# A change to a kernel

A Trainium2 kernel in raw Bass. Each change is traced through the code before it is run; then its result is given, and at the end why.

## The inputs

From the reference program:

~~~python
kernel_name = 'mk_perceiver_d1_seqx_r4_b5f8c8'
~~~

The reference program's inputs, by name, type and shape:

~~~text
x: float32 [64, 32, 256]
ctx_768: float32 [64, 257, 192]
L0_xattn_Wq: float32 [256, 256]
L0_xattn_bq: float32 [256]
L0_xattn_Wk: float32 [192, 256]
L0_xattn_bk: float32 [256]
L0_xattn_Wv: float32 [192, 256]
L0_xattn_bv: float32 [256]
L0_xattn_Wo: float32 [256, 256]
L0_xattn_bo: float32 [256]
L0_attn_W: float32 [256, 256]
L0_attn_proj: float32 [256]
L0_attn_concat_w: float32 [256, 512]
L0_attn_concat_b: float32 [256]
L0_ffn_Wg: float32 [8, 256]
L0_ffn_W1: float32 [8, 1024, 256]
L0_ffn_b1: float32 [8, 1024]
L0_ffn_Wo: float32 [256, 512]
L0_ffn_bo: float32 [256]
~~~

## The kernel

This version passes the check below. Parts that the changes do not touch are left out, as marked.

~~~python
from contextlib import ExitStack
import numpy as np
import concourse.bass as bass
from concourse import mybir
ALU = mybir.AluOpType
ACT = mybir.ActivationFunctionType
AX = mybir.AxisListType
F32 = mybir.dt.float32
F32R = mybir.dt.float32r
F16 = mybir.dt.float16
# ... lines 11 to 16 stand in the diff
EPS = 1e-5
# ... lines 18 to 24 stand in the diff
C_ID = 0
C_GM = 128
C_OM = 132
# ... lines 28 to 37 left out
C_END = 659
def constants():
# ... lines 40 to 44 left out
    c[:, C_R:C_R + 32] = p[:, None] % 32 == np.arange(32)
    c[:, C_MN:C_MN + 64] = np.where(np.arange(64) < (p % 64)[:, None], 0.0, NEG)
    c[:, C_M01] = (p % 64) >= 2
    c[:, C_M01 + 1] = (p % 64) < 2
    c[:, C_IOTA:C_IOTA + 8] = np.arange(8)
    c[:, C_U:C_U + 128] = p[:, None] < np.arange(128)
    c[:, C_I128:C_I128 + 128] = np.arange(128)
    c[:, C_ONE:C_ONE + 128] = 1.0
    c[:, C_PE] = np.where(p % 32 < 8, p % 32, -1)
# ... lines 54 to 65 stand in the diff
        def put(name, shape, dt=F32):
            size = 2 if dt == F16 else 4
            for n in shape[1:]:
                size *= n
            size = -(-size // 32) * 32
            at, end = top[0]
            assert at + size <= end, (name, at + size - end)
            top[0][0] += size
            return nc.alloc_sbuf_tensor_at(name, shape, dt, offset=at)
        area(0, 27)
        cst = put("cst", [128, C_END])
        xb = put("xb", [128, NTILE, C])
        bcol = put("bcol", [128, 8])
        bcc = put("bcc", [128, 3, C])
# ... lines 80 to 95 left out
        OT = put("OT", [128, 2, NT])
        area(123, 139)
        Wo = put("Wo", [128, 2, C])
        WaR = put("WaR", [128, 2, 2, C], F32R)
        WcR = put("WcR", [128, 2, 2, 2 * C], F32R)
        ident = cst[:, C_ID:C_ID + 128]
        s_c = sem("s_c")
        s_w = sem("s_w")
        s_w3 = sem("s_w3")
# ... lines 105 to 112 left out
        s_t0 = sem("s_t0")
# ... lines 114 to 120 stand in the diff
        s_hi = sem("s_hi")
# ... lines 122 to 131 stand in the diff
        s_xbb = sem("s_xbb")
        s_ws = sem("s_ws")
# ... lines 134 to 204 stand in the diff
            return [WcR[:, w, n - 1, :] for w in range(2)]
        with nc.Block() as block:
            @block.sync
            def _(sp):
                def load_x(g):
                    sp.dma_start(xa[:, 4 * g:4 * g + 4, :],
# ... lines 211 to 213 left out
                sp.dma_start(cst[:, :], d["cst"]).then_inc(s_c, 16)
                sp.dma_start(Wq[:, :, :], d["Wq"].rearrange("(k p) n -> p k n", p=128)).then_inc(s_c, 16)
                sp.dma_start(bcol[:, :], d["bcol"]).then_inc(s_c, 16)
                for i, w in enumerate(("Wk", "Wv")):
                    o = i * C
                    sp.dma_start(wA[:, 0, o:o + C], d[w][0:128, :]).then_inc(s_w, 16)
                    sp.dma_start(wA[0:64, 1, o:o + C], d[w][128:192, :]).then_inc(s_w, 16)
                    sp.dma_start(wA[64:128, 1, o:o + C], d[w][128:192, :]).then_inc(s_w, 16)
                def load_ctx(j):
# ... lines 223 to 225 left out
                    src = d["ctxT"]
                    sp.dma_start(cx[:, j % 2, 0, :, :], src[2 * j:2 * j + 2, 0:128, :].rearrange("b p n -> p b n")).then_inc(s, 16)
                    for h in range(2):
                        sp.dma_start(cx[64 * h:64 * h + 64, j % 2, 1, :, :],
                                     src[2 * j:2 * j + 2, 128:192, :].rearrange("b p n -> p b n")).then_inc(s, 16)
                load_ctx(0)
                sp.dma_start(c256[:, 0, :], d["c256"][0:128, :]).then_inc(s_w3, 16)
# ... lines 233 to 263 stand in the diff
                                     d["aW"].rearrange("(k p) n -> p k n", p=128)).then_inc(s_w2, 16)
                        sp.dma_start(wA[:, 1, :], d["cwT"][0:128].rearrange("p k n -> p (k n)")).then_inc(s_w2, 16)
                        sp.dma_start(WgT[:, :, :], d["WgT"].rearrange("(k p) n -> p k n", p=128)).then_inc(s_w2, 16)
                    if j == 10:
                        sp.wait_ge(s_wsd, 4)
                        sp.dma_start(wA[:, 0, :], d["cwT"][128:256].rearrange("p k n -> p (k n)")).then_inc(s_ws, 16)
# ... lines 270 to 273 left out
            @block.gpsimd
# ... lines 275 to 285 stand in the diff
                    if c == 0:
                        g.wait_ge(s_ep, 2)
                    g.tensor_tensor(rs[:, k], mv[:, k, 1], epw[:, 0, k], ALU.add).then_inc(s_ep, 1)
# ... lines 289 to 291 left out
                def wlow(n, h):
# ... lines 293 to 295 left out
                    g.tensor_tensor(lo[:, c], wA[:, n % 2, c], hi[:, c].bitcast(F32), ALU.subtract).then_inc(s_wsd, 1)
                    g.wait_ge(s_wsd, 2 * n + h + 1)
                rstd(0)
                def split(j, n):
                    b = j % 2
                    if n == 0:
                        g.wait_ge(s_cx[b], 48 * (j // 2 + 1))
                        g.wait_ge(s_v, 2 * (j - 1))
# ... lines 304 to 310 stand in the diff
                                        ).then_inc(s_lo, 1)
                    else:
                        g.wait_ge(s_lo, 2 * j + 1)
                        g.tensor_tensor(hA[64:128, b, 1, :, :], cx[64:128, b, 1, :, :],
                                        hA[64:128, b, 1, :, :].bitcast(F32), ALU.subtract).then_inc(s_lo, 1)
# ... lines 316 to 353 stand in the diff
                        m = (10, 12, 14, 16, 30, 32).index(i)
                        wlow(m // 2, m % 2)
                    if i == 47:
                        g.wait_ge(s_xb, 32)
                        g.wait_ge(s_basee, 1)
                    if 47 <= i < 47 + NTILE:
                        m = i - 47
                        g.tensor_tensor(xb[:, m, :], xb[:, m, :], base[:, :], ALU.add).then_inc(s_xbb, 1)
                        g.wait_ge(s_xbb, m + 1)
            @block.vector
            def _(v):
                def stats(c):
                    v.wait_ge(s_x[c], 16)
                    for n in range(4 * c, 4 * c + 4):
                        v.bn_stats(st[:, n, :], xa[:, n, :]).then_inc(s_st, 1)
# ... lines 369 to 371 left out
                def xnorm(c):
                    v.wait_ge(s_mv, 4 * c + 4)
                    v.wait_ge(s_rs, c + 1)
                    for n in range(4 * c, 4 * c + 4):
                        v.tensor_scalar(xa[:, n, :], xa[:, n, :], mv[:, n, 0:1], rs[:, n:n + 1],
                                        ALU.subtract, ALU.mult).then_inc(s_xn, 1)
# ... lines 378 to 402 stand in the diff
                v.wait_ge(s_c, 48)
                v.tensor_copy(wH[:, :, :], wA[:, :, :]).then_inc(s_wh, 1)
                v.wait_ge(s_wh, 1)
# ... lines 406 to 496 stand in the diff
                            stats(c)
                        if i % 16 == 4:
# ... lines 499 to 507 stand in the diff
                    for k in range(2):
# ... lines 509 to 515 stand in the diff
                    for n in range(2):
# ... lines 517 to 572 stand in the diff
                        a.wait_ge([s_w2, s_w2, s_ws][n], [48, 48, 16][n])
                        a.activation(whalves(n)[0], wA[:, n % 2, :], ACT.Copy).then_inc(s_wsh, 1)
# ... lines 575 to 596 stand in the diff
                    hi0, hi1 = hA[:, b, 0, bi, :], hA[:, b, 1, bi, :]
# ... lines 598 to 725 stand in the diff
        xTl = put("xTl", [128, 2, 512], F32R)
        hp = put("hp", [128, 2, 512])
        xn = put("xn", [128, 4, C])
        area(155, 207.75)
# ... lines 730 to 787 left out
        uses = [(("y", 0, h), u_x, h + 1) for h in range(2)]
# ... lines 789 to 808 left out
        def bank(*key):
# ... lines 810 to 832 left out
        with nc.Block() as block:
            @block.sync
            def _(sp):
# ... lines 836 to 848 left out
            def _(t):
# ... lines 850 to 852 left out
                def take(*key):
                    n = place[key]
                    if n >= 8:
                        _, s, val = uses[n - 8]
                        t.wait_ge(s, val)
                    return B[n % 8]
# ... lines 859 to 950 left out
            def _(v):
# ... lines 952 to 993 left out
                def first(k):
# ... lines 995 to 1097 left out
            def _(g):
# ... lines 1099 to 1125 left out
            def _(a):
# ... lines 1127 to 1203 left out
        gg = put("gg", [128, 2, 512])
# ... lines 1205 to 1255 left out
        with nc.Block() as block:
            @block.sync
            def _(sp):
# ... lines 1259 to 1272 left out
            def _(g):
# ... lines 1274 to 1325 left out
            def _(v):
# ... lines 1327 to 1405 left out
            def _(a):
# ... lines 1407 to 1426 left out
            def _(t):
# ... lines 1428 to 1432 left out
                t.matmul(B[0][:, 128:136], cst[:, C_ONE:C_ONE + 128], cum[:, NTILE, :], start=True, stop=True,
                         skip_group_check=True).then_inc(r_p, 1)
# ... lines 1435 to 1476 left out
                for j in range(NTILE):
# ... lines 1478 to 1482 left out
                    for m in range(4):
                        mm = t.matmul(B[4 + j % 4][:, 0:C], zT[:, j % 2, 128 * m:128 * m + 128], WoT[:, m, :],
                                      start=(m == 0), stop=(m == 3))
                    mm.then_inc(c_o, 1)
def bcast(ap, n):
    return bass.AP(tensor=ap.tensor, offset=ap.offset, ap=[[0, n]] + list(ap.ap))
def kernel(**inputs):
    import concourse.bacc as bacc
    from concourse.bass_utils import run_bass_kernel_spmd
# ... lines 1492 to 1497 stand in the diff
        "cst": constants(),
# ... lines 1499 to 1508 stand in the diff
        "cwT": a["L0_attn_concat_w"].T.reshape(2, 256, 256).transpose(1, 0, 2),
# ... lines 1510 to 1514 left out
# ... lines 1515 to 1521 stand in the diff
    r = run_bass_kernel_spmd(nc, [{"in_" + k: v for k, v in arrays.items()}], core_ids=[0])
    return r.results[0]["out"]
~~~

## The check

Each version is built for the chip and then run in the instruction-level simulator with its race detector on. The run must end, and the outputs must be finite and agree with the reference within bounds. A version can fail by a data race, a semaphore race, a deadlock, NaN or inf, wrong values, a read of memory that it has not written, or a refusal by the build. The simulator fills memory that was never written with NaN and refuses most reads of bytes that still belong to an earlier tile.

## Change 1, to the kernel above

~~~diff
--- before.py
+++ after.py
@@ -11,6 +11,7 @@
 I32 = mybir.dt.int32
 T, NQ, C, CK, NK = 64, 32, 256, 192, 257
 NKP = 258
+VC = 33
 NT = T * NQ
 NTILE = NT // 128
 CLAMP = 10000.0
@@ -18,7 +19,6 @@
 NEG = float(np.finfo(np.float32).min)
 E, HF = 8, 512
 NPAIR = T // 2
-CH = 2
 NS = 39
 BASE = 16512
 KB = 1024
@@ -54,12 +54,25 @@
     c[:, C_TH:C_TH + 16] = 128.0 * np.arange(16)
     c[:, C_TOK:C_TOK + 16] = 128 * np.arange(16) + p[:, None]
     return c
+def head_rows():
+    p = np.arange(128)
+    r = np.zeros((128, 2, 2, NQ), np.float32)
+    for hh in range(2):
+        for half in range(2):
+            r[:, hh, half, :] = (((p // 64 == half) & ((p // 32) % 2 == hh))[:, None]
+                                 & (p[:, None] % 32 == np.arange(NQ)))
+    return r.reshape(128, 2, 2 * NQ)
+def head_order():
+    g, half, hh, dd = np.meshgrid(np.arange(4), np.arange(2), np.arange(2), np.arange(16), indexing="ij")
+    return (g * 64 + half * 32 + hh * 16 + dd).transpose(1, 2, 0, 3).reshape(-1)
 def build(nc, d, out, vx_d, y_d, g_d):
     ctx = ExitStack()
     with ctx:
         def sem(name):
             return ctx.enter_context(nc.semaphore(name))
-        B = [ctx.enter_context(nc.psum_tensor(f"bank{i}", [128, 512], F32)) for i in range(8)]
+        S4 = ctx.enter_context(nc.psum_tensor("scores", [128, 4, 512], F32))
+        B = [S4[:, i, :] for i in range(4)]
+        B += [ctx.enter_context(nc.psum_tensor(f"bank{i}", [128, 512], F32)) for i in range(4, 8)]
         top = [0]
         def area(start, end):
             top[0] = [BASE + int(start * KB), BASE + int(end * KB)]
@@ -114,7 +127,6 @@
         s_t0e = sem("s_t0e")
         s_q = sem("s_q")
         s_qe = sem("s_qe")
-        s_bd = sem("s_bd")
         s_wh = sem("s_wh")
         s_wl = sem("s_wl")
         s_cx = [sem("s_cx0"), sem("s_cx1")]
@@ -122,10 +134,8 @@
         s_lo = sem("s_lo")
         s_vx = sem("s_vx")
         s_vxe = sem("s_vxe")
-        s_vz = sem("s_vz")
         s_vd = sem("s_vd")
-        s_vc = sem("s_vc")
-        s_vb = [sem("s_vb0"), sem("s_vb1")]
+        s_vt = [sem(f"s_vt{i}") for i in range(4)]
         s_v1 = sem("s_v1")
         s_base = sem("s_base")
         s_basee = sem("s_basee")
@@ -134,71 +144,67 @@
         s_wsh = sem("s_wsh")
         s_wsd = sem("s_wsd")
         s_k = sem("s_k")
+        s_ke = sem("s_ke")
         s_v = sem("s_v")
+        s_ve = sem("s_ve")
+        s_qb = sem("s_qb")
         s_s = sem("s_s")
-        s_t = sem("s_t")
-        s_tt = sem("s_tt")
-        s_o = sem("s_o")
-        s_ot = sem("s_ot")
         s_cl = sem("s_cl")
         s_nm = sem("s_nm")
+        s_ex = sem("s_ex")
+        s_t = sem("s_t")
         s_pte = [sem("s_pte0"), sem("s_pte1")]
-        s_kl = sem("s_kl")
-        s_ttl = sem("s_ttl")
-        s_vz2 = sem("s_vz2")
-        s_qb = sem("s_qb")
-        s_pz = sem("s_pz")
-        s_cm = sem("s_cm")
+        s_tm = sem("s_tm")
+        s_o = sem("s_o")
+        s_oa = sem("s_oa")
         s_rc = sem("s_rc")
-        s_rm = sem("s_rm")
         s_m = sem("s_m")
-        s_ke = sem("s_ke")
-        s_ve = sem("s_ve")
-        s_tte = sem("s_tte")
-        s_ex = sem("s_ex")
-        s_pt = sem("s_pt")
         s_ote = sem("s_ote")
         area(27, 107)
-        qh = put("qh", [128, 4, T, NQ])
-        ql = put("ql", [128, 2, T, NQ])
-        QH = put("QH", [128, 2, 4, 128], F32R)
-        QL = put("QL", [128, 2, 2, 128], F32R)
+        qT = put("qT", [128, 2, NT])
         xnT = put("xnT", [128, 2, 512])
-        qT = put("qT", [128, 2, 512])
         wA = put("wA", [128, 2, 2 * C])
         wH = put("wH", [128, 2, 2 * C], F32R)
         wL = put("wL", [128, 2, 2 * C], F32R)
         Wq = put("Wq", [128, 2, C])
         base = put("base", [128, C])
         c256 = put("c256", [128, 2, T])
-        area(22.375, 27)
-        lA = put("lA", [128, 2, 2, NKP], F32R)
-        area(137, 139)
-        Mb = put("Mb", [128, 2, C])
+        PT = put("PT", [128, 2, 2, 4, 128])
+        Pm = put("Pm", [128, 2, 4, NK])
+        kT = put("kT", [128, 2, 2, NKP])
+        QF = put("QF", [128, 2, 2, 128])
+        Vs = put("Vs", [128, 4, 2, 8, VC])
+        vx = put("vx", [T, 2, 4, VC])
+        R2 = put("R2", [128, 2, 2 * NQ])
         area(139, 207.75)
         cx = put("cx", [128, 2, 2, 2, NKP])
         hA = put("hA", [128, 2, 2, 2, NKP], F32R)
-        vx = put("vx", [T, 2, 4, 65], F32R)
-        Vs = put("Vs", [128, 3, 2, 4, 65])
-        Vw = put("Vw", [128, 2, CH, 260])
-        Vbd = put("Vbd", [96, 2, CH, 260], F32R)
-        KS = put("KS", [128, 2, 4, NKP], F32R)
-        Sc = put("Sc", [128, 2, 4, NK])
-        Pm = put("Pm", [128, 2, 4, NK])
-        PT = put("PT", [128, 2, 2, 4, 128])
-        mx = put("mx", [128, 2, 4])
+        lA = put("lA", [128, 2, 2, NKP], F32R)
+        Vt = put("Vt", [128, T, 4, VC])
+        tm = put("tm", [128, 2, 4, VC])
+        Os = put("Os", [128, 2, 4, VC])
+        Mb = put("Mb", [128, 2, 2, 4, 16])
+        rc = put("rc", [128, 2, 4])
         nm = put("nm", [128, 2, 4])
-        Pt = put("Pt", [128, 2, 96])
-        PTt = put("PTt", [96, 2, 128], F32R)
-        rc = put("rc", [128, 2, 4])
-        rm = put("rm", [128, 2, 4, 4])
         xa = xb
-        cf = cst
-        gm = cf[:, C_GM:C_GM + 4]
-        om = cf[:, C_OM:C_OM + 4]
-        pP = [B[2], B[3]]
-        pT = [B[4], B[5]]
-        pO = [B[6], B[7]]
+        gm = cst[:, C_GM:C_GM + 4]
+        pO = B[7]
+        uses = [(("t", 0, k), s_t0e, k + 1) for k in range(2)] + [(("q", 0, m), s_qe, m + 1) for m in range(2)]
+        for i in range(-1, T + 1):
+            for p in range(2):
+                if i + 1 < T:
+                    uses += [(("k", i + 1, p), s_ke, 2 * (i + 1) + p + 1)]
+                if 1 <= i:
+                    uses += [(("p", i - 1, p), s_pte[p], i)]
+            if i + 1 < T:
+                uses += [(("v", i + 1), s_ve, i + 2)]
+            if 0 <= i < 48 and i % 16 == 6:
+                uses += [(("t", i // 16 + 1, k), s_t0e, 2 * (i // 16 + 1) + k + 1) for k in range(2)]
+            if 0 <= i < 48 and i % 16 == 7:
+                uses += [(("q", i // 16 + 1, m), s_qe, 2 * (i // 16 + 1) + m + 1) for m in range(2)]
+        spot = {u[0]: n for n, u in enumerate(uses)}
+        def held(*key):
+            return B[4 + spot[key] % 3]
         def whalves(n):
             if n == 0:
                 return [WaR[:, w, :, :].rearrange("p k n -> p (k n)") for w in range(2)]
@@ -233,31 +239,22 @@
                 sp.dma_start(c256[0:64, 1, :], d["c256"][128:192, :]).then_inc(s_w3, 16)
                 sp.dma_start(Wo[:, :, :], d["xWo"].rearrange("(k p) n -> p k n", p=128)).then_inc(s_w3, 16)
                 sp.dma_start(bcc[:, :, :], bcast(d["brow"], 128)).then_inc(s_w3, 16)
+                sp.dma_start(R2[:, :, :], d["r2"]).then_inc(s_w3, 16)
                 load_ctx(1)
                 for g in range(1, 4):
                     load_x(g)
-                sp.wait_ge(s_vz, 1)
-                sp.dma_start(vx_d.rearrange("w g t c -> (w g t c)").rearrange("(p n) -> p n", p=128),
-                             Vw[:, :, :, :].rearrange("p a b c -> p (a b c)")).then_inc(s_vz2, 16)
-                sp.wait_ge(s_vz2, 16)
-                sp.wait_ge(s_vxe, 2)
-                sp.wait_ge(s_v1, 3)
-                for w in range(2):
-                    sp.dma_start(bass.AP(tensor=vx_d.tensor, offset=w * 4 * T * 260,
-                                         ap=[[260, T], [T * 260 + 65, 4], [1, 65]]), vx[:, w, :, :].bitcast(F32)).then_inc(s_vd, 16)
-                sp.wait_ge(s_vd, 32)
-                def load_vb(c):
-                    if c >= 2:
-                        sp.wait_ge(s_vc, c - 1)
-                    for n, w in enumerate((0, 1, 0)):
-                        sp.dma_start(Vw[32 * n:32 * n + 4, c % 2, :, :], vx_d[w, :, CH * c:CH * c + CH, :]
-                                     ).then_inc(s_vb[c % 2], 16)
-                load_vb(0)
-                load_vb(1)
+                sp.wait_ge(s_vxe, 1)
+                sp.wait_ge(s_v1, 2)
+                sp.dma_start(vx_d, vx[:, :, :, :].rearrange("p a b c -> p (a b c)")).then_inc(s_vd, 16)
+                sp.wait_ge(s_vd, 16)
+                for c in range(4):
+                    for h in range(2):
+                        sp.dma_start(Vt[64 * h:64 * h + 64, 16 * c:16 * c + 16, :, :].rearrange("p t a b -> p t (a b)"),
+                                     bass.AP(tensor=vx_d.tensor, offset=16 * c * 8 * VC + h * 4 * VC,
+                                             ap=[[0, 64], [8 * VC, 16], [1, 4 * VC]])).then_inc(s_vt[c], 16)
                 xbd = d["x"].rearrange("t (n b) c -> b t n c", b=2)
                 for j in range(2, NPAIR):
                     load_ctx(j)
-                    load_vb(j)
                     if j == 3:
                         sp.wait_ge(s_wl, 1)
                         sp.dma_start(wA[:, 0, :].rearrange("p (k n) -> p k n", k=2),
@@ -275,11 +272,8 @@
             def _(g):
                 g.memset(epw[:, 0, :], EPS).then_inc(s_ep, 1)
                 g.memset(epw[:, 1, :], -0.5).then_inc(s_ep, 1)
-                g.memset(Vw[:, :, :, :], 0.0).then_inc(s_vz, 1)
-                g.memset(Vs[:, :, :, :, 64:65], 1.0).then_inc(s_v1, 1)
-                g.memset(vx[:, 0, :, 64:65].bitcast(F32), 1.0).then_inc(s_v1, 1)
-                g.memset(vx[:, 1, :, 64:65].bitcast(F32), 0.0).then_inc(s_v1, 1)
-                g.memset(Pt[:, :, :], 0.0).then_inc(s_pz, 1)
+                g.memset(vx[:, :, :, 32:33], 1.0).then_inc(s_v1, 1)
+                g.memset(Vs[:, :, :, :, 32:33], 1.0).then_inc(s_v1, 1)
                 def rstd(c):
                     k = slice(4 * c, 4 * c + 4)
                     g.wait_ge(s_mv, 4 * c + 4)
@@ -304,7 +298,8 @@
                     if n == 2 and j < 2:
                         g.wait_ge(s_cx[b], 48)
                     if n < 2:
-                        g.tensor_scalar(hA[:, b, n, :, :], cx[:, b, n, :, :], 1.0, None, ALU.mult).then_inc(s_hi, 1)
+                        g.tensor_scalar(hA[:, b, n, :, :], cx[:, b, n, :, :], 1.0, 1.0, ALU.mult, ALU.mult
+                                        ).then_inc(s_hi, 1)
                     elif n == 2:
                         g.wait_ge(s_hi, 2 * j + 2)
                         g.tensor_tensor(lA[:, b, :, :], cx[:, b, 0, :, :], hA[:, b, 0, :, :].bitcast(F32), ALU.subtract
@@ -316,38 +311,50 @@
                         g.wait_ge(s_lo, 2 * j + 2)
                 def spread(i):
                     if i % 16 == 0:
-                        g.wait_ge(s_bd, 12 * (i // 16 + 1))
+                        g.wait_ge(s_qe, 2 * (i // 16) + 2)
                     if i >= 2:
-                        g.wait_ge(s_s, 4 * (i - 1))
-                    g.tensor_tensor(QH[:, i % 2, :, :].rearrange("p g (h q) -> p g h q", h=4),
-                                    qh[:, :, i, :].unsqueeze(2).broadcast_to([128, 4, 4, NQ]),
-                                    gm.unsqueeze(1).unsqueeze(3).broadcast_to([128, 4, 4, NQ]), ALU.mult
-                                    ).then_inc(s_qb, 1)
-                    g.tensor_tensor(QL[:, i % 2, :, :].rearrange("p g (h q) -> p g h q", h=4),
-                                    ql[:, :, i, :].unsqueeze(2).broadcast_to([128, 2, 4, NQ]),
+                        g.wait_ge(s_s, 2 * (i - 1))
+                    g.tensor_tensor(QF[:, i % 2, :, :].rearrange("p m (h q) -> p m h q", h=4),
+                                    qT[:, :, NQ * i:NQ * i + NQ].unsqueeze(2).broadcast_to([128, 2, 4, NQ]),
                                     gm.unsqueeze(1).unsqueeze(3).broadcast_to([128, 2, 4, NQ]), ALU.mult
                                     ).then_inc(s_qb, 1)
+                def tailpart(i):
+                    g.wait_ge(s_ex, 4 * i + 4)
+                    if i % 16 == 0:
+                        g.wait_ge(s_vt[i // 16], 32)
+                    if i >= 2:
+                        g.wait_ge(s_oa, i - 1)
+                    g.tensor_tensor(tm[:, i % 2, :, :], Vt[:, i, :, :],
+                                    Pm[:, i % 2, :, NK - 1].unsqueeze(2).broadcast_to([128, 4, VC]), ALU.mult
+                                    ).then_inc(s_tm, 1)
+                def norm(i):
+                    g.wait_ge(s_rc, i + 1)
+                    if i >= 2:
+                        g.wait_ge(s_o, i)
+                    g.tensor_tensor(Mb[:, i % 2, :, :, :],
+                                    Os[:, i % 2, :, 0:32].rearrange("p g (h c) -> p h g c", h=2),
+                                    rc[:, i % 2, :].unsqueeze(1).unsqueeze(3).broadcast_to([128, 2, 4, 16]), ALU.mult
+                                    ).then_inc(s_m, 1)
                 for n in (2, 3):
                     split(0, n)
-                for i in range(T):
-                    if i == 0:
-                        spread(0)
-                        g.wait_ge(s_pz, 1)
+                spread(0)
+                for n in (2, 3):
+                    split(1, n)
+                for i in range(T + 2):
                     if i + 1 < T:
                         spread(i + 1)
-                    if i == 0:
-                        for n in (2, 3):
-                            split(1, n)
+                    if 1 <= i <= T:
+                        tailpart(i - 1)
                     j, n = (i + 3) // 2 if i % 2 else (i + 2) // 2, 0 if i % 2 else 2
                     go = 2 <= j < NPAIR
                     if go:
                         split(j, n)
+                    if i >= 2:
+                        norm(i - 2)
+                    if go:
+                        if n == 2:
+                            g.wait_ge(s_m, i - 1)
                         split(j, n + 1)
-                    g.wait_ge(s_ex, 4 * i + 4)
-                    if i >= 2:
-                        g.wait_ge(s_tt, i - 1)
-                    g.tensor_copy(Pt[:, i % 2, :].rearrange("p (w g) -> p w g", w=3)[:, :, 0:4],
-                                  Pm[:, i % 2, :, NK - 1].unsqueeze(1).broadcast_to([128, 3, 4])).then_inc(s_pt, 1)
                     if i % 16 == 2 and i < 48:
                         rstd(i // 16 + 1)
                     if i in (10, 12, 14, 16, 30, 32):
@@ -378,25 +385,8 @@
                 def qevac(c):
                     for m in range(2):
                         v.wait_ge(s_q, 2 * c + m + 1)
-                        if c:
-                            v.wait_ge(s_bd, 12 * c)
-                        v.tensor_scalar(qT[:, m, :], pT[m][:, :], bcol[:, m:m + 1], 0.25, ALU.add, ALU.mult
-                                        ).then_inc(s_qe, 1)
-                def qsplit(c, n):
-                    m, n = n // 6, n % 6
-                    k = slice(16 * c, 16 * c + 16)
-                    gg = n % 2
-                    r = slice(64 * gg, 64 * gg + 64)
-                    o = slice(64 * (1 - gg), 128 - 64 * gg)
-                    src = qT[r, m, :].rearrange("p (t b) -> p t b", b=NQ)
-                    v.wait_ge(s_qe, 2 * c + m + 1)
-                    if n < 2:
-                        v.tensor_copy(qh[r, 2 * m + gg, k, :].bitcast(F32R), src).then_inc(s_bd, 1)
-                    elif n < 4:
-                        v.tensor_copy(qh[o, 2 * m + gg, k, :].bitcast(F32R), src).then_inc(s_bd, 1)
-                    else:
-                        v.wait_ge(s_bd, 12 * c + 6 * m + gg + 1)
-                        v.tensor_tensor(ql[r, m, k, :], src, qh[r, 2 * m + gg, k, :], ALU.subtract).then_inc(s_bd, 1)
+                        v.tensor_scalar(qT[:, m, 512 * c:512 * c + 512], held("q", c, m)[:, :], bcol[:, m:m + 1], 0.25,
+                                        ALU.add, ALU.mult).then_inc(s_qe, 1)
                 stats(0)
                 xnorm(0)
                 v.wait_ge(s_w, 16 * 6)
@@ -406,91 +396,53 @@
                 v.tensor_tensor(wL[:, :, :], wA[:, :, :], wH[:, :, :].bitcast(F32), ALU.subtract).then_inc(s_wl, 1)
                 qevac(0)
                 v.wait_ge(s_vx, 1)
-                vs = B[6][0:T, 0:C].rearrange("p (g c) -> p g c", g=4)
-                v.tensor_copy(vx[:, 0, :, 0:64], vs).then_inc(s_vxe, 1)
-                v.wait_ge(s_vxe, 1)
-                v.tensor_tensor(vx[:, 1, :, 0:64], vs, vx[:, 0, :, 0:64].bitcast(F32), ALU.subtract).then_inc(s_vxe, 1)
+                v.tensor_copy(vx[:, :, :, 0:32], B[0][0:T, 0:C].rearrange("p (g a c) -> p a g c", g=4, a=2)
+                              ).then_inc(s_vxe, 1)
                 v.wait_ge(s_base, 1)
-                v.tensor_tensor(base[:, :], B[7][:, 0:C], bcc[:, 0, :], ALU.add).then_inc(s_basee, 1)
-                for n in range(12):
-                    qsplit(0, n)
-                def clip(i, g):
-                    v.wait_ge(s_s, 4 * i + g + 1)
-                    v.tensor_scalar(Sc[:, i % 2, g, :], B[g % 2][:, 0:NK], -CLAMP, -CLAMP, ALU.max, ALU.max,
-                                    accum_out=mx[:, i % 2, g:g + 1]).then_inc(s_cl, 1)
+                v.tensor_tensor(base[:, :], B[1][:, 0:C], bcc[:, 0, :], ALU.add).then_inc(s_basee, 1)
+                def clip(i, p):
+                    v.wait_ge(s_s, 2 * i + p + 1)
+                    if i >= 2:
+                        v.wait_ge(s_t, 2 * (i - 2) + p + 1)
+                        v.wait_ge(s_tm, i - 1)
+                    v.tensor_scalar(Pm[:, i % 2, 2 * p:2 * p + 2, :], S4[:, 2 * p:2 * p + 2, 0:NK], -CLAMP, CLAMP,
+                                    ALU.max, ALU.min).then_inc(s_cl, 1)
                 def negmax(i, p):
-                    v.wait_ge(s_cl, 4 * i + 2 * p + 2)
-                    sc = Sc[:, i % 2, 2 * p:2 * p + 2, :].rearrange("p a b -> p (a b)")
-                    v.tensor_scalar(sc, sc, CLAMP, None, ALU.min).then_inc(s_cm, 1)
-                    v.tensor_scalar(nm[:, i % 2, 2 * p:2 * p + 2], mx[:, i % 2, 2 * p:2 * p + 2], CLAMP, -1.0,
-                                    ALU.min, ALU.mult).then_inc(s_nm, 1)
-                def klow(i, m):
-                    v.wait_ge(s_ke, 4 * i + 2 * m + 2)
-                    for gg in range(2):
-                        r = slice(64 * gg, 64 * gg + 64)
-                        o = slice(64 * (1 - gg), 128 - 64 * gg)
-                        v.scalar_tensor_tensor(out=KS[o, i % 2, 2 * m + gg, :], in0=pP[(3 * i + m) % 2][r, 0:NKP],
-                                               scalar=bcol[r, 2 + m:3 + m], in1=KS[r, i % 2, 2 * m + gg, :].bitcast(F32),
-                                               op0=ALU.add, op1=ALU.subtract).then_inc(s_kl, 1)
-                def taillow(i):
-                    v.wait_ge(s_tte, i + 1)
-                    n = 3 * (i + 2) + 1
-                    v.tensor_tensor(PTt[64:96, i % 2, :], pP[n % 2][64:96, 384:512], PTt[64:96, i % 2, :].bitcast(F32),
-                                    ALU.subtract).then_inc(s_ttl, 1)
-                def vcopy(c):
-                    v.wait_ge(s_vb[c % 2], 48 * (c // 2 + 1))
-                    if c >= 2:
-                        v.wait_ge(s_o, CH * (c - 1))
-                    v.tensor_copy(Vbd[:, c % 2, :, :], Vw[0:96, c % 2, :, :]).then_inc(s_vc, 1)
-                def otsum(i):
-                    v.wait_ge(s_ot, i + 1)
-                    v.tensor_reduce(OT[:, :, :].rearrange("p m (b t) -> p m b t", t=T)[:, :, :, i],
-                                    pO[i % 2][:, 0:C].rearrange("p (m h q) -> p m q h", m=2, h=4), AX.X, ALU.add
-                                    ).then_inc(s_ote, 1)
+                    v.wait_ge(s_cl, 2 * i + p + 1)
+                    v.tensor_reduce(nm[:, i % 2, 2 * p:2 * p + 2], Pm[:, i % 2, 2 * p:2 * p + 2, :], AX.X, ALU.max,
+                                    negate=True).then_inc(s_nm, 1)
+                def ptevac(i):
+                    v.wait_ge(s_t, 2 * i + 2)
+                    if i >= 2:
+                        v.wait_ge(s_o, i - 1)
+                    v.tensor_copy(PT[:, i % 2, 1, :, :].rearrange("p a b -> p (a b)"), held("p", i, 1)[:, :]
+                                  ).then_inc(s_pte[1], 1)
+                def total(i):
+                    v.wait_ge(s_o, i + 1)
+                    v.wait_ge(s_tm, i + 1)
+                    if i >= 2:
+                        v.wait_ge(s_m, i - 1)
+                    v.tensor_tensor(Os[:, i % 2, :, :].rearrange("p a b -> p (a b)"), pO[:, 0:4 * VC],
+                                    tm[:, i % 2, :, :].rearrange("p a b -> p (a b)"), ALU.add).then_inc(s_oa, 1)
                 def recip(i):
-                    v.wait_ge(s_o, i + 1)
-                    v.reciprocal(rc[:, i % 2, :], pO[i % 2][:, 0:260].rearrange("p (g c) -> p g c", g=4)[:, :, 64]
-                                 ).then_inc(s_rc, 1)
-                def rmask(i):
-                    v.wait_ge(s_rc, i + 1)
-                    v.tensor_tensor(rm[:, i % 2, :, :], rc[:, i % 2, :].unsqueeze(2).broadcast_to([128, 4, 4]),
-                                    om.unsqueeze(1).broadcast_to([128, 4, 4]), ALU.mult).then_inc(s_rm, 1)
-                def norm(i):
-                    v.wait_ge(s_rm, i + 1)
-                    v.tensor_tensor(Mb[:, i % 2, :].rearrange("p (g h c) -> p g h c", g=4, h=4),
-                                    pO[i % 2][:, 0:260].rearrange("p (g c) -> p g c", g=4)[:, :, 0:64]
-                                    .rearrange("p g (h c) -> p g h c", h=4),
-                                    rm[:, i % 2, :, :].unsqueeze(3).broadcast_to([128, 4, 4, 16]), ALU.mult
-                                    ).then_inc(s_m, 1)
-                klow(0, 0)
-                klow(0, 1)
+                    v.wait_ge(s_oa, i + 1)
+                    v.reciprocal(rc[:, i % 2, :], Os[:, i % 2, :, 32]).then_inc(s_rc, 1)
+                def otevac(i):
+                    v.wait_ge(s_o, i + 2)
+                    v.tensor_copy(OT[:, :, :].rearrange("p m (b t) -> p m b t", t=T)[:, :, :, i],
+                                  pO[:, 256:320].rearrange("p (m q) -> p m q", m=2)).then_inc(s_ote, 1)
                 for i in range(T + 3):
                     if i < T:
-                        clip(i, 0)
+                        for p in range(2):
+                            clip(i, p)
+                            negmax(i, p)
+                    if 2 <= i < T + 2:
+                        total(i - 2)
+                        recip(i - 2)
                     if i >= 3:
-                        otsum(i - 3)
-                    if 2 <= i < T + 2:
-                        recip(i - 2)
-                    if i < T:
-                        clip(i, 1)
-                    if 2 <= i < T + 2:
-                        rmask(i - 2)
-                    if i < T:
-                        negmax(i, 0)
-                    if i + 1 < T:
-                        klow(i + 1, 0)
-                    if 2 <= i < T + 2:
-                        norm(i - 2)
-                    if i < T:
-                        clip(i, 2)
-                        clip(i, 3)
-                        negmax(i, 1)
-                    if i + 1 < T:
-                        klow(i + 1, 1)
+                        otevac(i - 3)
                     if 1 <= i <= T:
-                        taillow(i - 1)
-                    if i % 2 == 0 and i < T:
-                        vcopy(i // 2)
+                        ptevac(i - 1)
                     if i < 48:
                         c = i // 16 + 1
                         if i % 16 == 2:
@@ -499,9 +451,6 @@
                             xnorm(c)
                         if i % 16 == 7:
                             qevac(c)
-                        if 8 <= i % 16 < 14:
-                            for n in range(2):
-                                qsplit(c, 2 * (i % 16 - 8) + n)
             @block.scalar
             def _(a):
                 def qchunk(c):
@@ -509,7 +458,7 @@
                         a.wait_ge(s_t0, 2 * c + k + 1)
                         if c:
                             a.wait_ge(s_q, 2 * c)
-                        a.activation(xnT[:, k, :], pT[k][:, :], ACT.Copy).then_inc(s_t0e, 1)
+                        a.activation(xnT[:, k, :], held("t", c, k)[:, :], ACT.Copy).then_inc(s_t0e, 1)
                 qchunk(0)
                 for j in range(2):
                     a.wait_ge(s_cx[j], 48)
@@ -517,56 +466,45 @@
                         a.activation(hA[:, j, n, :, :], cx[:, j, n, :, :], ACT.Copy).then_inc(s_hi, 1)
                 def kevac(i, m):
                     a.wait_ge(s_k, 2 * i + m + 1)
-                    n = 3 * i + m
-                    if m == 1 and i >= 2:
-                        a.wait_ge(s_tt, i - 1)
-                    for gg in range(2):
-                        r = slice(64 * gg, 64 * gg + 64)
-                        a.activation(KS[r, i % 2, 2 * m + gg, :], pP[n % 2][r, 0:NKP], ACT.Identity,
-                                     bias=bcol[r, 2 + m:3 + m]).then_inc(s_ke, 1)
+                    if i >= 2:
+                        a.wait_ge(s_s, 2 * (i - 2) + m + 1)
+                    a.activation(kT[:, i % 2, m, :], held("k", i, m)[:, 0:NKP], ACT.Identity, bias=bcol[:, 2 + m:3 + m]
+                                 ).then_inc(s_ke, 1)
                 def vevac(i):
                     a.wait_ge(s_v, i + 1)
-                    n = 3 * i + 2
                     if i == 0:
-                        a.wait_ge(s_v1, 3)
-                    a.activation(Vs[:, i % 3, :, :, 0:64],
-                                 pP[n % 2][:, :].rearrange("p (c g e) -> p c g e", c=2, g=4), ACT.Copy
+                        a.wait_ge(s_v1, 2)
+                    if i >= 4:
+                        a.wait_ge(s_o, i - 3)
+                    a.activation(Vs[:, i % 4, :, :, 0:32],
+                                 held("v", i)[:, :].rearrange("p (c g e) -> p c g e", c=2, g=8), ACT.Copy
                                  ).then_inc(s_ve, 1)
-                def tevac(i):
-                    a.wait_ge(s_tt, i + 1)
-                    n = 3 * (i + 2) + 1
-                    if i + 2 < T:
-                        a.wait_ge(s_kl, 4 * (i + 2) + 4)
-                    a.activation(PTt[:, i % 2, :], pP[n % 2][0:96, 384:512], ACT.Copy).then_inc(s_tte, 1)
-                def ptevac(i, p):
-                    a.wait_ge(s_t, 2 * i + p + 1)
-                    a.activation(PT[:, i % 2, p, :, :].rearrange("p a b -> p (a b)"), pT[p][:, :], ACT.Copy
-                                 ).then_inc(s_pte[p], 1)
+                def ptevac(i):
+                    a.wait_ge(s_t, 2 * i + 1)
+                    if i >= 2:
+                        a.wait_ge(s_o, i - 1)
+                    a.activation(PT[:, i % 2, 0, :, :].rearrange("p a b -> p (a b)"), held("p", i, 0)[:, :], ACT.Copy
+                                 ).then_inc(s_pte[0], 1)
                 def exps(i, g):
-                    a.wait_ge(s_cm, 2 * i + g // 2 + 1)
                     a.wait_ge(s_nm, 2 * i + g // 2 + 1)
-                    a.activation(Pm[:, i % 2, g, :], Sc[:, i % 2, g, :], ACT.Exp, bias=nm[:, i % 2, g:g + 1]
+                    a.activation(Pm[:, i % 2, g, :], Pm[:, i % 2, g, :], ACT.Exp, bias=nm[:, i % 2, g:g + 1]
                                  ).then_inc(s_ex, 1)
-                for i in range(-1, T + 2):
-                    if i + 1 < T:
-                        kevac(i + 1, 0)
-                    if 1 <= i <= T:
-                        ptevac(i - 1, 0)
+                for i in range(-1, T + 1):
                     if 0 <= i < T:
                         exps(i, 0)
                         exps(i, 1)
                     if i + 1 < T:
+                        kevac(i + 1, 0)
+                    if 1 <= i:
+                        ptevac(i - 1)
+                    if i + 1 < T:
                         kevac(i + 1, 1)
-                    if 1 <= i <= T:
-                        ptevac(i - 1, 1)
                     if 0 <= i < T:
                         exps(i, 2)
                         exps(i, 3)
-                    if 1 <= i <= T:
-                        tevac(i - 1)
                     if i + 1 < T:
                         vevac(i + 1)
-                    if i < 48 and i % 16 == 6:
+                    if 0 <= i < 48 and i % 16 == 6:
                         qchunk(i // 16 + 1)
                     if i in (8, 10, 28):
                         n = (8, 10, 28).index(i)
@@ -575,22 +513,26 @@
             @block.tensor
             def _(t):
                 t.wait_ge(s_c, 48)
+                def take(*key):
+                    n = spot[key]
+                    if n >= 3:
+                        _, s, val = uses[n - 3]
+                        t.wait_ge(s, val)
+                    return B[4 + n % 3]
                 def qturn(c):
                     for k in range(2):
-                        if c:
-                            t.wait_ge(s_pte[k], 16 * c - 10)
+                        b = take("t", c, k)
                         for j in range(4 * c, 4 * c + 4):
                             t.wait_ge(s_xn, j + 1)
-                            mm = t.transpose(pT[k][:, 128 * (j % 4):128 * (j % 4) + 128], xa[:, j, 128 * k:128 * k + 128],
+                            mm = t.transpose(b[:, 128 * (j % 4):128 * (j % 4) + 128], xa[:, j, 128 * k:128 * k + 128],
                                              ident)
                         mm.then_inc(s_t0, 1)
                 def qproj(c):
                     t.wait_ge(s_t0e, 2 * c + 2)
                     for m in range(2):
-                        if c:
-                            t.wait_ge(s_pte[m], 16 * c - 9)
+                        b = take("q", c, m)
                         for k in range(2):
-                            mm = t.matmul(pT[m][:, :], Wq[:, k, 128 * m:128 * m + 128], xnT[:, k, :],
+                            mm = t.matmul(b[:, :], Wq[:, k, 128 * m:128 * m + 128], xnT[:, k, :],
                                           start=(k == 0), stop=(k == 1))
                         mm.then_inc(s_q, 1)
                 def terms(b, bi):
@@ -598,128 +540,101 @@
                     lo0 = lA[:, b, bi, :]
                     return [(hi0, wH[:, 0, :]), (hi0, wL[:, 0, :]), (lo0, wH[:, 0, :]),
                             (hi1, wH[:, 1, :]), (hi1, wL[:, 1, :])]
-                def wait_pp(n):
-                    if n < 2:
-                        return
-                    i, r = (n - 2) // 3, (n - 2) % 3
-                    if r == 2:
-                        t.wait_ge(s_ve, i + 1)
-                    else:
-                        t.wait_ge(s_kl, 4 * i + 2 * r + 2)
-                        if r == 1 and i >= 2:
-                            t.wait_ge(s_ttl, i - 1)
                 def kproj(i, m):
-                    n = 3 * i + m
-                    wait_pp(n)
+                    b = take("k", i, m)
                     t.wait_ge(s_lo, 2 * (i // 2 + 1))
                     for e, (c, w) in enumerate(terms((i // 2) % 2, i % 2)):
-                        mm = t.matmul(pP[n % 2][:, 0:NKP], w[:, 128 * m:128 * m + 128], c, start=(e == 0), stop=(e == 4))
+                        mm = t.matmul(b[:, 0:NKP], w[:, 128 * m:128 * m + 128], c, start=(e == 0), stop=(e == 4))
                     mm.then_inc(s_k, 1)
                 def vproj(i):
-                    n = 3 * i + 2
-                    wait_pp(n)
+                    b = take("v", i)
                     for c in range(2):
                         for e, (x, w) in enumerate(terms((i // 2) % 2, i % 2)):
-                            mm = t.matmul(pP[n % 2][:, C * c:C * c + C], x[:, 128 * c:128 * c + 128], w[:, C:2 * C],
+                            mm = t.matmul(b[:, C * c:C * c + C], x[:, 128 * c:128 * c + 128], w[:, C:2 * C],
                                           start=(e == 0), stop=(e == 4))
                     mm.then_inc(s_v, 1)
-                def scores(i, p):
-                    t.wait_ge(s_kl, 4 * i + 2 * p + 2)
-                    t.wait_ge(s_qb, 2 * i + 2)
-                    for gg in range(2):
-                        if 4 * i + 2 * p >= 2:
-                            t.wait_ge(s_cl, 4 * i + 2 * p - 1 + gg)
-                        g = 2 * p + gg
-                        r = slice(64 * gg, 64 * gg + 64)
-                        t.matmul(B[gg][:, 0:NKP], QH[:, i % 2, g, :], KS[:, i % 2, g, :], start=True, stop=False)
-                        t.matmul(B[gg][:, 0:NKP], QL[r, i % 2, p, :], KS[r, i % 2, g, :], start=False, stop=True
-                                 ).then_inc(s_s, 1)
+                def scores(i):
+                    t.wait_ge(s_qb, i + 1)
+                    for m in range(2):
+                        t.wait_ge(s_ke, 2 * i + m + 1)
+                        if i:
+                            t.wait_ge(s_cl, 2 * (i - 1) + m + 1)
+                        for gg in range(2):
+                            r = slice(64 * gg, 64 * gg + 64)
+                            mm = t.matmul(B[2 * m + gg][:, 0:NKP], QF[r, i % 2, m, :], kT[r, i % 2, m, :],
+                                          start=True, stop=True)
+                        mm.then_inc(s_s, 1)
                 def transp(i, p):
+                    b = take("p", i, p)
                     t.wait_ge(s_ex, 4 * i + 2 * p + 2)
-                    if i >= 1:
-                        t.wait_ge(s_pte[p], i)
-                    if i % 16 == 6 and i < 48:
-                        t.wait_ge(s_t0e, 2 * (i // 16 + 1) + p + 1)
-                    if i % 16 == 7 and i < 48:
-                        t.wait_ge(s_qe, 2 * (i // 16 + 1) + p + 1)
-                    if i == 0:
-                        t.wait_ge(s_qe, 2)
                     for gg in range(2):
                         for c in range(2):
                             o = 256 * gg + 128 * c
-                            mm = t.transpose(pT[p][:, o:o + 128], Pm[:, i % 2, 2 * p + gg, 128 * c:128 * c + 128], ident)
+                            mm = t.transpose(b[:, o:o + 128], Pm[:, i % 2, 2 * p + gg, 128 * c:128 * c + 128], ident)
                     mm.then_inc(s_t, 1)
-                def tail(i):
-                    t.wait_ge(s_pt, i + 1)
-                    n = 3 * (i + 2) + 1
-                    if i + 2 >= T:
-                        t.wait_ge(s_ve, T)
-                        t.wait_ge(s_ttl, i)
-                    t.transpose(pP[n % 2][0:96, 384:512], Pt[:, i % 2, :], ident).then_inc(s_tt, 1)
-                def pv(i):
+                def weigh(i):
+                    t.wait_ge(s_ve, i + 1)
+                    if i >= 1:
+                        t.wait_ge(s_oa, i)
                     if i >= 2:
                         t.wait_ge(s_ote, i - 1)
-                    t.wait_ge(s_ve, i + 1)
                     first = True
                     for p in range(2):
                         t.wait_ge(s_pte[p], i + 1)
                         for gg in range(2):
                             g = 2 * p + gg
                             for c in range(2):
-                                t.matmul(pO[i % 2][:, 65 * g:65 * g + 65], PT[:, i % 2, p, 2 * gg + c, :],
-                                         Vs[:, i % 3, c, g, :], start=first, stop=False, skip_group_check=True)
+                                for h in range(2):
+                                    r = slice(64 * h, 64 * h + 64)
+                                    mm = t.matmul(pO[r, VC * g:VC * g + VC], PT[:, i % 2, p, 2 * gg + c, r],
+                                                  Vs[:, i % 4, c, 2 * g + h, :], start=first, stop=(c == 1),
+                                                  skip_group_check=True)
                                 first = False
-                def pvtail(i):
-                    t.wait_ge(s_ttl, i + 1)
-                    c = i // CH
-                    t.wait_ge(s_vc, c + 1)
-                    t.matmul(pO[i % 2][:, 0:260], PTt[:, i % 2, :], Vbd[0:96, c % 2, i % CH, :], start=False, stop=True,
-                             skip_group_check=True).then_inc(s_o, 1)
+                    return mm
                 def gather(i):
                     t.wait_ge(s_m, i + 1)
-                    for m in range(2):
-                        mm = t.transpose(pO[i % 2][:, 128 * m:128 * m + 128], Mb[:, i % 2, 128 * m:128 * m + 128], ident)
-                    mm.then_inc(s_ot, 1)
+                    if i == T - 1:
+                        t.wait_ge(s_ote, i)
+                    for hh in range(2):
+                        mm = t.matmul(pO[64 * hh:64 * hh + 64, 256:320],
+                                      Mb[:, i % 2, hh, :, :].rearrange("p g c -> p (g c)"), R2[:, hh, :],
+                                      start=True, stop=True, skip_group_check=True)
+                    return mm
                 qturn(0)
                 qproj(0)
                 t.wait_ge(s_w, 16 * 6)
-                t.wait_ge(s_w3, 16 * 4)
+                t.wait_ge(s_w3, 16 * 5)
                 for k in range(2):
                     K = 128 - 64 * k
-                    mm = t.matmul(B[6][0:T, 0:C], c256[0:K, k, :], wA[0:K, k, C:2 * C], start=(k == 0), stop=(k == 1))
+                    mm = t.matmul(B[0][0:T, 0:C], c256[0:K, k, :], wA[0:K, k, C:2 * C], start=(k == 0), stop=(k == 1))
                 mm.then_inc(s_vx, 1)
                 for k in range(2):
-                    mm = t.matmul(B[7][:, 0:C], bcol[:, 4 + k:5 + k].broadcast_to([128, 128]), Wo[:, k, :],
+                    mm = t.matmul(B[1][:, 0:C], bcol[:, 4 + k:5 + k].broadcast_to([128, 128]), Wo[:, k, :],
                                   start=(k == 0), stop=(k == 1))
                 mm.then_inc(s_base, 1)
                 t.wait_ge(s_wl, 1)
-                t.wait_ge(s_vxe, 1)
-                t.wait_ge(s_basee, 1)
-                for i in range(-1, T + 2):
+                for i in range(-1, T + 3):
+                    if i == 0:
+                        t.wait_ge(s_vxe, 1)
+                        t.wait_ge(s_basee, 1)
                     if 0 <= i < T:
-                        scores(i, 0)
+                        scores(i)
+                    if 2 <= i < T + 2:
+                        mm = weigh(i - 2)
+                    if i >= 3:
+                        mm = gather(i - 3)
                     if i >= 2:
-                        pvtail(i - 2)
-                    if i + 1 < T:
-                        kproj(i + 1, 0)
-                    if 1 <= i <= T:
-                        transp(i - 1, 0)
-                    if 0 <= i < T:
-                        scores(i, 1)
-                    if i + 1 < T:
-                        kproj(i + 1, 1)
-                    if 1 <= i <= T:
-                        tail(i - 1)
-                        transp(i - 1, 1)
+                        mm.then_inc(s_o, 1)
+                    for p in range(2):
+                        if i + 1 < T:
+                            kproj(i + 1, p)
+                        if 1 <= i <= T:
+                            transp(i - 1, p)
                     if i + 1 < T:
                         vproj(i + 1)
-                    if 1 <= i <= T:
-                        pv(i - 1)
-                    if i >= 2:
-                        gather(i - 2)
-                    if i < 48 and i % 16 == 6:
+                    if 0 <= i < 48 and i % 16 == 6:
                         qturn(i // 16 + 1)
-                    if i < 48 and i % 16 == 7:
+                    if 0 <= i < 48 and i % 16 == 7:
                         qproj(i // 16 + 1)
         area(139, 155)
         xTh = put("xTh", [128, 2, 512], F32R)
@@ -1492,6 +1407,7 @@
     nc = bacc.Bacc("TRN2", target_bir_lowering=False, num_devices=1)
     a = {k: np.asarray(v) for k, v in inputs.items()}
     ctx = a["ctx_768"]
+    order = head_order()
     col = lambda v: v.reshape(-1, 128).T
     arrays = {
         "x": a["x"],
@@ -1499,10 +1415,11 @@
         "Wq": a["L0_xattn_Wq"],
         "Wk": a["L0_xattn_Wk"],
         "Wv": a["L0_xattn_Wv"],
-        "xWo": a["L0_xattn_Wo"],
+        "xWo": a["L0_xattn_Wo"][order],
+        "r2": head_rows(),
         "ctxT": np.concatenate([ctx, ctx[:, -1:]], axis=1).transpose(0, 2, 1),
         "c256": ctx[:, NK - 1, :].T,
-        "bcol": np.concatenate([col(a["L0_xattn_bq"]), col(a["L0_xattn_bk"]), col(a["L0_xattn_bv"]),
+        "bcol": np.concatenate([col(a["L0_xattn_bq"]), col(a["L0_xattn_bk"]), col(a["L0_xattn_bv"][order]),
                                 col(a["L0_attn_proj"])], axis=1),
         "brow": np.stack([a["L0_xattn_bo"], a["L0_attn_concat_b"], a["L0_ffn_bo"]]),
         "aW": a["L0_attn_W"],
@@ -1515,7 +1432,7 @@
     arrays = {k: np.ascontiguousarray(v) for k, v in arrays.items()}
     d = {k: nc.dram_tensor("in_" + k, v.shape, F32, kind="ExternalInput").ap() for k, v in arrays.items()}
     out = nc.dram_tensor("out", [T, NQ, C], F32, kind="ExternalOutput").ap()
-    vx_d = nc.dram_tensor("vx_d", [2, 4, T, 260], F32, kind="Internal").ap()
+    vx_d = nc.dram_tensor("vx_d", [T, 8 * VC], F32, kind="Internal").ap()
     y_d = nc.dram_tensor("y_d", [NT, C], F32, kind="Internal").ap()
     g_d = nc.dram_tensor("g_d", [NS * 128, HF], F32, kind="Internal").ap()
     build(nc, d, out, vx_d, y_d, g_d)
~~~

### Trace

1. Hunks in order.
- Constants: `VC = 33` in, `CH` out. `head_rows`, `head_order` new.
- PSUM: `S4` [128,4,512] gives B[0..3]; B[4..7] stay separate.
- Semaphores: `s_vt[0..3]`, `s_tm`, `s_oa` in; `s_bd`, `s_kl`, `s_tt`, `s_ot`, `s_vb` and others out.
- SBUF: new `qT`, `kT`, `QF`, `Vs` (4 slots), `Vt`, `tm`, `Os`, `R2`; `lA` and `Mb` move.
- `uses`/`spot`/`held`: banks 4-6 rotate. `pO` is bank 7.
- sync: `R2` load, one `vx_d` store, eight `Vt` loads.
- gpsimd: `spread`, `tailpart`, `norm`. vector: `clip`, `negmax`, `ptevac`, `total`, `recip`, `otevac`. scalar: `kevac`, `vevac`, `ptevac`, in-place `exps`. tensor: `take`, `scores`, `weigh`, `gather`.
- Host: `xWo` and `bv` rows reordered, `r2` added, `vx_d` reshaped.

2. Space. area(27,107) is 81920 bytes. qT 16384, xnT 4096, wA/wH/wL 12288, Wq 2048, base 1024, c256 512, PT 8192, Pm 8224, kT 4128, QF 2048, Vs 8448, vx 1056, R2 512 sum to 68960. area(139,207.75) is 70400: cx 8256, hA 8256, lA 4128, Vt 33792, tm and Os 2112, Mb 1024, rc and nm 64 make 57632. Both fit. PSUM is 4 + 4 banks.

3. Do `take` and `uses` agree? PE order is t00,t01,q00,q01, then per iteration k0,p0,k1,p1,v with t or q after v. The list is built the same way, with the same conditions. n=3 (q01) waits `s_t0e` 1; k(0,0) n=4 waits `s_t0e` 2 on bank 5, which t01 held; k(0,1) waits `s_qe` 1; v(0) waits `s_qe` 2. Counts match: `kevac(i,m)` brings `s_ke` to 2i+m+1, `ptevac(i-1)` brings `s_pte[p]` to i, `vevac(i+1)` brings `s_ve` to i+2.

4. Can the rotation close a cycle? In a middle trip k0' waits for the previous k1, p0' for the previous p1, k1' for the previous v, p1' for k0', v' for p0'. Scalar runs exps(i,0..1), kevac(i+1,0), ptevac(i-1), kevac(i+1,1), exps(i,2..3), vevac(i+1). exps(i) needs only `scores(i)` and vector's clip, issued before this trip's projections. At i=6, t0 waits for k1 and t1 for p1 (vector `ptevac(5)`). At i=7, p0 waits for t0 (qchunk(1) at the end of scalar trip 6), k1 for t1; q1 waits for p1, and vector does `ptevac(6)` before `qevac(1)`. At i=8, p0 and k1 wait for q0 and q1. No circle.

5. Bank 7. `weigh(i)` runs at PE trip i+2 and waits `s_oa` ≥ i (total(i-1) read) and `s_ote` ≥ i-1 (otevac(i-2) read); the last gather before it is gather(i-2), at trip i+1. `gather(i)` runs at trip i+3, behind weigh(i+1), whose `s_ote` ≥ i covers otevac(i-1) and whose `s_oa` ≥ i+1 covers total(i). At trip T+2 there is no weigh; `t.wait_ge(s_ote, i)` with i=63 covers otevac(62), and `s_m` ≥ 64 implies total(63). `s_o` reaches k-1 at trip k: total(i) waits i+1 (trip i+2), otevac(i) waits i+2 (trip i+3); otevac(63) waits 65, the final value. Vector and PE do not meet in the bank.

6. Written bits. `first` turns False after the h loop of c=0, so both halves start once: rows 0-63 and 64-127. As the Trainium skill's PSUM page says, a starting matmul clears bits over the bank and only the quadrants written, so each half needs its own start. c=1 adds; later g columns find clear bits and overwrite. Gather's start clears bits after weigh's sums are complete, and leaves their data. Sound.

7. Head layout. `Vs[..., 2*g+h, :]` holds heads 4g+2h and 4g+2h+1 for PT columns 64h to 64h+63. `norm` splits c into hh. `R2` keeps p//64==half, (p//32)%2==hh, p%32==q: head 2·half+hh. Output row is 64hh+16g+dd, column block half. `head_order` yields half,hh,g,dd with value 64g+32half+16hh+dd, matching OT's m·128+row. `bv[order]` meets the reordered Wo rows. The off-head 16 columns are dropped. Correct.

8. Tail key. `vx` is (a g c), with a the half; row stride 264; `Vt` half h starts at h·132. Column 32 is 1 in vx, so Os column 32 is the full denominator. SP waits `s_vxe` 1, `s_v1` 2, and `s_vd` 16 before reading back. `s_vt[c]` gets two DMAs, and the wait of 32 is the full count, as the skill's DMA page demands.

9. Slot reuse. `Pm`: clip(i,p) waits `s_t` ≥ 2(i-2)+p+1 and `s_tm` ≥ i-1; exps(i-2) precedes those transposes. `exps` in place waits `s_nm`, after negmax read. `nm` reuse is covered by the same chain. `tm`: `s_oa` ≥ i-1. `Os` and `rc`: `s_m` ≥ i-1 in total. `Mb`: `s_o` ≥ i, gather(i-2) at trip i+1. `PT`: `s_o` ≥ i-1 is weigh(i-2). `Vs`: `s_o` ≥ i-3 is weigh(i-4). `kT`: `s_s` for i-2. `QF`: `s_s` ≥ 2(i-1). All exact.

10. Same-engine reads after writes: negmax waits `s_cl`, recip waits `s_oa`. S4 banks: scores(i,m) waits `s_cl` ≥ 2(i-1)+m+1, and clip p reads exactly banks 2p,2p+1. B[0] and B[1] from the preamble: `s_vxe` and `s_basee` are awaited at i==0. The row tiles of one scores pair go to different banks.

11. Gpsimd progress. At trip i, norm(i-2) needs total(i-2), hence PE trip i, whose gather(i-3) needs norm(i-3) from gpsimd trip i-1. Split(2,3) at trip 2 sits behind norm(0); kproj(4), which needs it, is in PE trip 3, later than `s_o`=1 at trip 2. Split n=0 at odd i waits `s_v` ≥ i+1, vproj(i) at PE trip i-1. No circle. Last trips: tailpart(63) at 64, norm(63) at 65.

12. Legality. Gpsimd touches no PSUM now or before. `total` has one PSUM input. Matmul outputs start at partition 0 or 64. `s_w3` has five loads and the wait is 80. `wA` is overwritten at j==3 after `s_wl`; the c256 matmul is covered by SP's earlier `s_vxe` wait. Lines of load_ctx and later phases using B are left out, so they are not judged.

13. Weighing: no printed line leads to a fault. The riskiest new access is gather sharing bank 7 with weigh and two vector readers; `t.wait_ge(s_oa, i)` with `t.wait_ge(s_ote, i - 1)`, plus the T-1 wait, closes it. A pass is the forecast; what remains is the unseen lines and builder acceptance of the half-column fp32 matmuls.

Verdict before the run: it passes the check (chance of passing: 85 in 100).

### Result

The version passed the check. It also gave the right result on a Trainium2 chip.

## Why change 1 passed

A near version failed with a data race:

~~~text
RaceCondition: Serialization hazard (Pool instruction with Q7 core 4 reading SBUF partitions 64-79 then Pool instruction with Q7 core 0 reading SBUF partitions 64-79): the earlier instruction is Pool instruction #25 and engine Pool is only synchronized with Pool instructions through #24 when the current instruction issues; two Q7 cores both reading, or both writing, the same 16 SBUF partitions at the same time can corrupt data and hang the Pool engine (seen on trn2 hardware). Make the Pool engine wait for the earlier instruction's completion before it issues the current one.
Earlier instruction:
[cut]
~~~

From that version to this one:

~~~diff
--- before.py
+++ after.py
@@ -353,4 +353,6 @@
                         norm(i - 2)
                     if go:
+                        if n == 2:
+                            g.wait_ge(s_m, i - 1)
                         split(j, n + 1)
                     if i % 16 == 2 and i < 48:
~~~

The place that could most easily have broken is the gpsimd loop on even trips. There `split(j, 2)`, then `norm(i - 2)`, then `split(j, 3)` are issued in a row. `norm` takes all 128 partitions from start 0, so core 4 reads 64-79. `split(j, 3)` takes `hA[64:128, ...]` and `cx[64:128, ...]`, so core 0 reads 64-79.

Its own wait, `g.wait_ge(s_lo, 2 * j + 1)`, covers only `split(j, 2)`, issued before `norm`. The added `g.wait_ge(s_m, i - 1)` is the value `norm(i - 2)` itself raises: at trip 2, `s_m` ≥ 1 after `norm(0)`.

The near version lacks exactly that wait. Its message names core 4, then core 0, on partitions 64-79, with Pool synchronized only through #24 when #25 is the earlier instruction. That #25 is `norm(0)` is likely: the message's instruction text is cut and part of `rstd` is left out.

The deciding rule comes from the message: two Q7 cores must not read the same 16 partitions at once, so Pool must wait first. In the other direction, the closing `g.wait_ge(s_lo, 2 * j + 2)` holds back the next start-0 instruction. On the chip this version was right; no chip run of the near version is shown.

The trace in hindsight. The forecast was right, but no step tests which Q7 core reads which partitions. Step 11 sees that "Split(2,3) at trip 2 sits behind norm(0)" and checks progress only; the deciding `g.wait_ge(s_m, i - 1)` is not quoted anywhere.

Step 4 is false in "needs only `scores(i)` and vector's clip": `exps` waits `s_nm`, so `negmax` is needed too. The absence of a cycle still holds.

The byte sums 68960 and 57632, the bank rotation, and the `s_o` count ending at 65 recount correctly. The result settles step 13's doubt about the half-column fp32 matmuls. Step 12 declares its left-out lines openly.

To carry over. When Pool work is interleaved anew, check each neighbouring pair of Pool instructions whose operands start at different partitions, and confirm that the second waits for the instruction directly before it, not only for its data producer.
